# A change to a kernel

A Trainium2 kernel in raw Bass. Each change is traced through the code before it is run; then its result is given, and at the end why.

## The inputs

From the reference program:

~~~python
kernel_name = 'mk_prb_d4_jaxref_r8_68fd24'
~~~

The reference program's inputs, by name, type and shape:

~~~text
L0_attn_x: float32 [1, 1024, 256]
L0_attn_wq: float32 [256, 256]
L0_attn_wk: float32 [256, 256]
L0_attn_wv: float32 [256, 256]
L0_attn_wo: float32 [256, 256]
L0_attn_fq1_w: float32 [16, 16]
L0_attn_fq1_b: float32 [16]
L0_attn_fq2_w: float32 [16, 16]
L0_attn_fq2_b: float32 [16]
L0_attn_fk1_w: float32 [16, 16]
L0_attn_fk1_b: float32 [16]
L0_attn_fk2_w: float32 [16, 16]
L0_attn_fk2_b: float32 [16]
L0_attn_norm_w: float32 [16]
L0_ffn_gate_cp: float32 [2033]
L0_ffn_up_cp: float32 [2033]
L0_ffn_down_cp: float32 [2033]
L1_attn_wq: float32 [256, 2048]
L1_attn_wk: float32 [256, 2048]
L1_attn_wv: float32 [256, 2048]
L1_attn_wo: float32 [2048, 256]
L1_ffn_gate_w: float32 [256, 7]
L1_ffn_expert_bias: float32 [7]
L1_ffn_shared_w1: float32 [1, 256, 256]
L1_ffn_shared_w2: float32 [1, 128, 256]
L1_ffn_routed_w1: float32 [7, 256, 256]
L1_ffn_routed_w2: float32 [7, 128, 256]
L2_attn_Wi: float32 [256, 256]
L2_attn_Wf: float32 [256, 256]
L2_attn_Wg: float32 [256, 256]
L2_attn_Wo: float32 [256, 256]
L2_attn_g_norm_weight: float32 [256]
L2_ffn_weight: float32 [256, 256]
L2_ffn_bias: float32 [256]
L3_attn_W_in: float32 [256, 256]
L3_attn_b_in: float32 [256]
L3_attn_W_gx: float32 [8, 32, 16]
L3_attn_b_gx: float32 [8, 16]
L3_attn_W_ga: float32 [8, 32, 16]
L3_attn_b_ga: float32 [8, 16]
L3_attn_a_real: float32 [128]
L3_attn_a_imag: float32 [128]
L3_attn_W_out: float32 [256, 256]
L3_attn_b_out: float32 [256]
L3_ffn_w_gate_up: float32 [2048, 256]
L3_ffn_w_proj: float32 [256, 1024]
~~~

## The kernel

This version passes the check below. Parts that the changes do not touch are left out, as marked.

~~~python
import numpy as np
from contextlib import ExitStack
import concourse.bass as bass
from concourse import mybir
F32 = mybir.dt.float32
F32R = mybir.dt.float32r
BF16 = mybir.dt.bfloat16
U8 = mybir.dt.uint8
I32 = mybir.dt.int32
ALU = mybir.AluOpType
ACT = mybir.ActivationFunctionType
AX = mybir.AxisListType
P = 128
T, D = 1024, 256
NT = T // P
KD = D // P
BW = 512
NB = T // BW
TPB = BW // P
# ... lines 20 to 33 left out
H1, DH = 16, 128
WINDOW = 128
SC1 = float(DH) ** -0.5
ER = 7
E1 = ER + 1
CAP = T // ER
ROUNDS, REST = CAP // 8, CAP % 8
SLOTS = ER * CAP
LEAD = 80
EXP_W = KD * D + D
SPLIT = H1 - 2
assert LEAD < CAP <= 2 * LEAD and SLOTS < T and 2 * CAP <= BW and ROUNDS // 2 + 1 < SPLIT - 2
assert ROUNDS % 2 == 0 and REST and ROUNDS // 2 < H1
# ... lines 47 to 63 left out
ALL = slice(None)
C_ID, C_CAUSAL, C_BD, C_WIN, C_ONE = 0, 128, 256, 384, 640
C_PAR = 768
C_OFF = 770
C_32ND = 771
C_COS = 772
# ... lines 70 to 79 left out
def build(nc, dram, out):
    ctx = ExitStack()
    with ctx:
# ... lines 83 to 87 left out
        xT = sb("xT", KD * T)[:, :].rearrange("p (k t) -> p k t", k=KD)
        const = sb("const", C_COS)[:, :]
# ... lines 90 to 96 left out
        minus_half = sb("minus_half", TPB)[:, :]
# ... lines 98 to 109 left out
        ident = const[:, C_ID:C_ID + P]
        causal = const[:, C_CAUSAL:C_CAUSAL + P]
        bdmask = const[:, C_BD:C_BD + P]
        winmask = const[:, C_WIN:C_WIN + 2 * P]
        ones = const[:, C_ONE:C_ONE + P]
# ... lines 115 to 129 left out
        def group(ready, bank=None):
# ... lines 131 to 153 left out
        ln_var, ln_inv, xn_ready, xT_ready, x_added = (
            sem("ln_var"), sem("ln_inv"), sem("xn_ready"), sem("xT_ready"), sem("x_added"))
# ... lines 156 to 158 left out
        kpar_ready, ktok_ready, st_ready, kv_read, kvbd_ready = (
            sem("kpar_ready"), sem("ktok_ready"), sem("st_ready"), sem("kv_read"), sem("kvbd_ready"))
# ... lines 161 to 194 left out
        idx_ready, rows_cleared, scattered, xg_loaded, combined = (
            sem("idx_ready"), sem("rows_cleared"), sem("scattered"), sem("xg_loaded"), sem("combined"))
        gathered = [sem(f"gathered{q}") for q in range(2 * NB)]
# ... lines 198 to 202 left out
        xg_rows = nc.dram_tensor("xg_rows", (T, D), F32, kind="Internal").ap()
        y_rows = nc.dram_tensor("y_rows", (SLOTS + 1, D), F32, kind="Internal").ap()
# ... lines 205 to 209 left out
        m.at = hid0_at + NI * T
# ... lines 211 to 222 left out
        k0 = m.grid(KD, T)
# ... lines 224 to 226 left out
        kpar = [m.grid(KD, T) for _ in range(2)]
# ... lines 228 to 243 left out
        xn1 = m.grid(NT, D)
# ... lines 245 to 252 left out
        qsin = m.grid(4, BW)
        S1_at = m.at
        S1 = m.grid(NT, 2 * P)
        pT1 = m.cols(NT * 2 * P).rearrange("p (t s q) -> p t s q", t=NT, s=2)
        oT1 = [z.cols(T) for _ in range(2)]
        rsum, rinv, nmax = m.cols(NT), m.cols(NT), m.cols(NT)
        aff = m.grid(NT, ER)
        beats_at = m.at
        beats = m.cols(ER * NT * ER).rearrange("p (o t e) -> p o t e", o=ER, t=NT)
        route = Carve(arena1, beats_at)
        ktab, kwt, kown = route.grid(NT, ER), route.grid(NT, ER), route.grid(NT, ER)
        dest, wtok, miss = route.grid(2, NT), route.grid(2, NT), route.grid(2, NT)
        idx = route.cols(2 * NT).bitcast(I32)
        rank, picked, score = m.grid(NT, ER), m.grid(NT, ER), m.grid(NT, ER)
        top8 = m.cols(8)[0:ER, :]
        m.at += m.at % 2
        y_at = m.at
        affT, sT0, wT1, sT = m.cols(T)[0:ER, :], m.cols(T)[0:ER, :], m.cols(T)[0:ER, :], m.cols(T + 8)[0:ER, :]
        y = Carve(arena1, y_at)
        yg, rhid = y.grid(ER, 2 * D), [y.cols(CAP) for _ in range(3)]
        assert y.at <= m.at
        qraw = m.grid(4, BW)
        xg = xT.rearrange("p k t -> p (k t)").rearrange("p (t d) -> p t d", t=NT)
        got = [xg, xn1]
        xgT = m.grid(KD, T)
        esilu, ehid = [xgT[:, n, :].rearrange("p (a c) -> p a c", a=2) for n in range(2)]
        EXP_A = 4 * EXP_W + KD * D
        wr = [m.cols(EXP_A), Carve(arena1).cols(ER * EXP_W - EXP_A)]
        def expert(e, at, n):
            at += e * EXP_W
            return wr[0][:, at:at + n] if at < EXP_A else wr[1][:, at - EXP_A:at - EXP_A + n]
        w1s, w2s = wv1, wqk[:, 0:D]
        w1s2 = [z.cols(KD * D) for _ in range(2)]
        w2s2 = [z.cols(D) for _ in range(2)]
        shid2 = [z.cols(T) for _ in range(2)]
        m = Carve(arena)
        xn2 = m.grid(NT, D)
        fa, fneg, isil, o2, osq2, gsil, z2 = (m.grid(KD, T) for _ in range(7))
        bwT = m.grid(KD, D)
        bwt = m.grid(2, D)
        bw_alpha = m.cols(2)
        ms2 = m.grid(3, NT)
        m = Carve(arena)
        xn3 = m.grid(NT, D)
# ... lines 297 to 317 left out
        for b in range(NB):
            g_xT[0][b] = groups(xT_ready, KD)
            for mm in range(4):
                g_raw0[mm][b] = group(raw0_ready)
# ... lines 322 to 325 left out
        g_f = {}
        for kind in (1, 0):
            for b in range(NB):
                seconds, firsts = groups(f2_ready, KD), groups(f1_ready, KD)
                for half in range(KD):
                    g_f[kind, b, half] = (seconds[half], firsts[half])
# ... lines 332 to 346 left out
        HEAD0 = dict(uses=list(uses), added=counts[x_added], left=list(left_by))
# ... lines 348 to 356 left out
        before = list(uses)
# ... lines 358 to 364 left out
        HEAD1 = dict(uses=[HEAD0["uses"][b] + uses[b] - before[b] for b in range(8)], added=HEAD0["added"] + len(g_s2), left=list(left_by))
        for b in range(8):
            uses[b] += PER_HEAD[b] * (H1 - SPLIT) - (b in (2, 3))
        counts[x_added] += 4 * (H1 - SPLIT)
        left_by = [(rope_half, 4 * H1 - 1), (rope_half, 4 * H1), (smax_ready, 4 * H1 - 1), (smax_ready, 4 * H1)]
# ... lines 370 to 399 left out
        def given_back(sem_of, n, last_of_block):
            b, q = divmod(n, NI)
# ... lines 402 to 404 left out
        def _(sp):
            sp.dma_start(x[:, 0:TPB, :], dram["x"][:, 0:TPB, :]).then_inc(x_loaded, 16)
            sp.dma_start(x[:, TPB:NT, :], dram["x"][:, TPB:NT, :]).then_inc(x_rest, 16)
# ... lines 408 to 418 left out
            sp.dma_start(y_rows[SLOTS:SLOTS + 1, :], kvbd[0:1, 0, :]).then_inc(rows_cleared, 16)
            sp.wait_ge(x_added, HEAD0["added"])
# ... lines 421 to 442 left out
            sp.dma_start(xg, xg_rows.rearrange("(t p) d -> p t d", p=P)).then_inc(xg_loaded, 16)
            sp.dma_start(wr[1], dram["wr"][:, EXP_A:]).then_inc(wr_loaded, 16)
            sp.wait_ge(wv_split, H1 // 2)
            sp.dma_start(w1s, dram["w1s"]).then_inc(w1s_loaded, 16)
            sp.wait_ge(wqk_split, H1)
# ... lines 448 to 461 left out
        def _(pe):
# ... lines 463 to 465 left out
            def turn_xn(layer, xn, b):
                for k in range(KD):
                    g = g_xT[layer][b][k]
                    reuse(g)
                    for tt in range(TPB):
                        t = b * TPB + tt
# ... lines 472 to 486 left out
            def tok(t):
                return slice(t * P, (t + 1) * P)
# ... lines 489 to 496 left out
            def spline(c):
                pe.wait_ge(spl_x, c + 1)
                for s in range(2):
                    for w in range(3):
                        reuse(g_spl[c][w][s])
                    for w in range(3):
                        mine = slice(w * SPG, (w + 1) * SPG)
# ... lines 504 to 506 left out
            for b in range(NB):
# ... lines 508 to 511 left out
                for mm in range(4):
                    base = (A_Q, A_K)[mm // KD] + (mm % KD) * P
                    wide(g_raw0[mm][b], lambda k: lA[:, base + k * D:base + k * D + P], xT, b)
# ... lines 515 to 520 left out
            def features(kind, b):
                for n in range(2):
                    at = A_BD + (2 * kind + 1 - n) * P
                    for half in range(KD):
                        reuse(g_f[kind, b, half][n])
                    for i in range(4):
                        rows_in = slice(32 * i, 32 * i + 32)
                        for half in range(KD):
                            j, g = (i + half) % 4, g_f[kind, b, half][n]
                            last = pe.matmul(g.ps[32 * j:32 * j + 32, :], lA[rows_in, at + 32 * i:at + 32 * i + 32],
                                             raw0[rows_in, KD * kind + half, b * BW:(b + 1) * BW], start=True, stop=True)
                            if i == 3:
                                last.then_inc(g.full_sem, 1)
            for mm in range(4):
                for b in range(NB):
                    pe.wait_ge(*g_raw0[mm][b].ready)
            for kind in (1, 0):
                for b in range(NB):
                    features(kind, b)
            pe.wait_ge(*g_f[1, NB - 1, KD - 1][1].ready)
            for p in range(NT // 2):
                g = g_ktok[p]
                reuse(g)
                for tt in range(2):
                    for k in range(KD):
                        last = pe.transpose(g.ps[:, tt * D + k * P:tt * D + (k + 1) * P], k0[:, k, tok(2 * p + tt)], ident)
                last.then_inc(g.full_sem, 1)
            def scores0(c):
                for g in g_s0[c]:
                    reuse(g)
                for a in range(4):
                    half, par = divmod(a, 2)
                    for j, g in enumerate(g_s0[c]):
                        last = pe.matmul(g.ps[:, a * P:(a + 1) * P], kpar[par][32 * j:32 * j + 32, half, tok(c)],
                                         q0[32 * j:32 * j + 32, half, tok(c)], start=True, stop=True)
                        if a == 3:
                            last.then_inc(g.full_sem, 1)
            def gate_up0(c, b, n):
                wide(g_gu0[c][b][n], lambda k: V[n][:, k * I0 + c * P:k * I0 + (c + 1) * P], xT, b)
            def values0(c):
                g = g_o0[c]
                pe.wait_ge(vpar_ready, c + 1)
                for j in range(4):
                    pe.wait_ge(*g_s0[c][j].ready)
                for half in range(KD):
                    for par in range(2):
                        for j in range(4):
                            at = half * P + 32 * j
                            last = pe.matmul(g.ps[32 * j:32 * j + 32, tok(half)], vpar[c % 2][:, par, at:at + 32], st0[c % 2][:, j, 2 * half + par, :],
# ... lines 570 to 578 stand in the diff
                gate_up0(c, 0, 0)
                gate_up0(c, 0, 1)
                if c < NT - 1:
                    g = g_kv0[c]
                    reuse(g)
                    for k in range(KD):
                        last = pe.matmul(g.ps[:, tok(k)], ktok[:, c, tok(k)], v0[:, c, tok(k)], start=True, stop=True)
                    last.then_inc(g.full_sem, 1)
                gate_up0(c, 1, 0)
                g = g_o0[c]
                reuse(g)
                if c > 0:
                    pe.wait_ge(kvbd_ready, c + 1)
                    for k in range(KD):
                        pe.matmul(g.ps[:, tok(k)], kvbd[:, c, tok(k)], q0[:, k, tok(c)], start=(k == 0), stop=False,
                                  skip_group_check=True)
                values0(c).then_inc(g.full_sem, 1)
                gate_up0(c, 1, 1)
# ... lines 597 to 607 left out
            for b in range(NB):
                turn_xn(1, xn1, b)
# ... lines 610 to 616 left out
            def project_qk(h, j, pair=None):
                mm, b = 1 - j % 2, j // 2
# ... lines 619 to 624 left out
                split_product(ps[j % 2], [(cut(parts(wqk2), ALL, tok(mm * KD + k)), cut(parts(xT1), ALL, k, slice(b * BW, (b + 1) * BW)))
# ... lines 626 to 637 left out
            def scores(h, gs):
                for g in gs:
# ... lines 640 to 642 left out
                    for tt in range(2):
# ... lines 644 to 647 left out
                        for i in range(4):
                            rows_out, at = slice(32 * i, 32 * i + 32), tt * 2 * P + 32 * i
# ... lines 650 to 652 left out
            def turn_probs(h, g, base):
                pe.wait_ge(exp_done, h * 4 + (g + 1))
                if g < 2:
                    pe.wait_ge(x_added, h * 4 + (base["added"] - 1 + g))
# ... lines 657 to 664 left out
            def weigh_values(h, pair, c, g, base):
                mine = slice(c * DH, (c + 1) * DH)
                pe.wait_ge(pT_ready, h * 4 + (g + 1))
                if g % 2 == 0:
                    pe.wait_ge(*base["left"][6 + g // 2])
                    pe.wait_ge(x_added, h * 4 + (base["added"] - 3 + g // 2))
                if g == 0:
                    pe.wait_ge(v1_ready, pair * 4 + 4)
                for tt in range(2):
                    t = 2 * g + tt
                    if t:
                        pe.matmul(ps[6 + g // 2][:, tok(t % TPB)], v1[:, t - 1, mine], pT1[:, t, 0, :], start=True, stop=False)
                    last = pe.matmul(ps[6 + g // 2][:, tok(t % TPB)], v1[:, t, mine], pT1[:, t, 1, :], start=(t == 0), stop=True)
# ... lines 678 to 735 left out
            for b in range(NB):
                g = g_sT[b]
                reuse(g)
                for tt in range(TPB):
                    last = pe.transpose(g.ps[0:ER, tok(tt)], score[:, b * TPB + tt, :], ident)
# ... lines 741 to 766 left out
            def shared_in(b):
                pe.wait_ge(w1s_split, 1)
                for n, g in enumerate(g_s1[b]):
                    reuse(g)
                    split_product(g.ps, [(cut(parts(w1s2), ALL, tok(k * KD + n)), cut(parts(xT1), ALL, k, slice(b * BW, (b + 1) * BW)))
# ... lines 772 to 791 left out
            for b in range(NB):
                for k in range(KD):
                    g = g_tx[b][k]
                    reuse(g)
                    for tt in range(TPB):
                        last = pe.transpose(g.ps[:, tok(tt)], xg[:, b * TPB + tt, tok(k)], ident)
# ... lines 798 to 813 left out
            for left in HEAD1["left"][0:4]:
                pe.wait_ge(*left)
            head(H1 // 2 - 1, 0, True, True, HEAD1, beside=shared_out)
            head(H1 // 2 - 1, 1, False, False, HEAD1)
            def turn_ternary(ns):
                for n in ns:
# ... lines 820 to 822 left out
                    for s in range(8):
                        if n < 4:
                            k, r = divmod(s, 4)
# ... lines 826 to 837 left out
            for b in range(NB):
                turn_xn(2, xn2, b)
# ... lines 840 to 866 left out
            def hidden_of(n):
                b, q = divmod(n, NI)
# ... lines 869 to 875 left out
            for b in range(NB):
# ... lines 877 to 883 left out
                for half in range(KD):
                    g = g_xh3[b][half]
                    reuse(g)
                    split_product(g.ps, [(cut(parts(win3), ALL, tok(k * KD + half)), cut(parts(xT3), ALL, k, slice(b * BW, (b + 1) * BW)))
# ... lines 888 to 898 left out
            def collect(n):
                b, q = divmod(n, NI)
# ... lines 901 to 922 left out
            def sum_squares(b):
# ... lines 924 to 927 left out
                for m, (part, weight) in enumerate(((sum3, const[:, C_32ND:C_32ND + 1]), (hsq3[n % RING3], ones[:, 0:1]))):
                    for tt in range(TPB):
                        last = pe.matmul(g.ps[:, tt:tt + 1], part[:, tok(tt)], weight, start=(m == 0 and tt == 0),
                                         stop=(m == 1 and tt == TPB - 1), skip_group_check=True)
# ... lines 932 to 968 left out
        def _(act):
            act.dma_start(const, dram["const"]).then_inc(const_loaded, 16)
# ... lines 971 to 977 left out
            def first_cubics(c, after=lambda w: None):
                for w in range(3):
                    g = g_spl[c][w][0]
                    act.wait_ge(*g.full)
                    act.activation(V[w][:, c * BW:(c + 1) * BW], g.ps, ACT.Copy).then_inc(g.ready_sem, 1)
                    after(w)
            def cast_ternary(n):
                if n == 0:
                    act.wait_ge(raw_loaded, 16)
                act.activation(w16[:, n * I0:(n + 1) * I0], raw3[:, n * I0:(n + 1) * I0], ACT.Copy).then_inc(w16_cast, 1)
            def keep_v0(p):
                g = g_v0[p]
                act.wait_ge(*g.full)
                act.activation(v0[:, 2 * p:2 * p + 2, :], g.ps.rearrange("p (t d) -> p t d", t=2), ACT.Copy).then_inc(g.ready_sem, 1)
            for b in range(NB):
                keep_xT(0, [b])
                for mm in range(4):
# ... lines 995 to 1005 stand in the diff
                g = g_f[kind, b, half][0]
                act.wait_ge(*g.full)
                if n >= 2:
                    act.wait_ge(f1_ready, n - 1)
                if kind == 0:
                    act.activation(f2s[:, n % 2, :], g.ps, ACT.Identity, scale=DK0 ** -0.5, bias=small[:, 8:9]).then_inc(g.ready_sem, 1)
                else:
                    act.activation(f2s[:, n % 2, :], g.ps, ACT.Identity, bias=lA[:, A_COL + 3:A_COL + 4]).then_inc(g.ready_sem, 1)
            for p in range(NT // 2):
                g = g_ktok[p]
                act.wait_ge(*g.full)
                act.activation(ktok[:, 2 * p:2 * p + 2, :], g.ps.rearrange("p (t d) -> p t d", t=2), ACT.Copy).then_inc(g.ready_sem, 1)
            act.wait_ge(const_loaded, 16)
            act.activation(ident16, ident, ACT.Copy).then_inc(id16_ready, 1)
            act.wait_ge(col3, 1)
            k = step(act.activation(small[:, 1:2], small[:, 0:1], ACT.Exp, scale=-1.0), act_done)
            act.wait_ge(act_done, k)
# ... lines 1023 to 1044 left out
            for b in range(NB):
                for k in range(KD):
                    g, at = g_xT[1][b][k], slice(b * BW, (b + 1) * BW)
# ... lines 1048 to 1159 left out
            head(H1 // 2 - 1, 0, True, False, HEAD1)
            head(H1 // 2 - 1, 1, False, False, HEAD1)
            def keep_ternary(ns):
                for n in ns:
# ... lines 1164 to 1171 left out
            for b in range(NB):
                keep_xT(2, [b])
                for half in range(KD):
                    g, at = g_gate2[0][half][b], slice(b * BW, (b + 1) * BW)
# ... lines 1176 to 1214 left out
            def keep_hidden(n):
                act.wait_ge(*g_gu3[n][1].ready)
                if n >= RING3:
                    b, q = divmod(n - RING3, NI)
# ... lines 1219 to 1271 left out
        def _(dve):
# ... lines 1273 to 1276 left out
            def measure(tiles):
                for t in tiles:
                    step(dve.bn_stats(stats[:, t, :], x[:, t, :]), dve_done)
            def normalise(layer, xn, b):
                after(counts[dve_done])
                for t in range(b * TPB, (b + 1) * TPB):
                    k = step(dve.bn_aggr(mv[:, t, :], stats[:, t, :]), dve_done)
                after(k)
                inv = slice(b * TPB, (b + 1) * TPB)
                dve.tensor_scalar(lnw[:, inv], mv[:, inv, 1], EPS, None, ALU.add).then_inc(ln_var, 1)
                dve.wait_ge(ln_inv, NB * layer + b + 2)
                for t in range(b * TPB, (b + 1) * TPB):
                    dve.tensor_scalar(xn[:, t, :], x[:, t, :], mv[:, t, 0:1], lnw[:, t:t + 1], ALU.subtract, ALU.mult).then_inc(xn_ready, 1)
            def add_pair(g, p):
                dve.wait_ge(*g.full)
                dve.tensor_tensor(x[:, 2 * p:2 * p + 2, :], x[:, 2 * p:2 * p + 2, :],
                                  g.ps.rearrange("p (t d) -> p t d", t=2), ALU.add).then_inc(g.ready_sem, 1)
            def x_is(value):
                dve.wait_ge(x_added, value)
            dve.wait_ge(x_loaded, 16)
            measure(range(TPB))
            normalise(0, xn0, 0)
            dve.wait_ge(x_rest, 16)
            measure(range(TPB, NT))
            normalise(0, xn0, 1)
            dve.wait_ge(spline_loaded, 48)
            for c in range(SPB // BW):
                at = slice(c * BW, (c + 1) * BW)
                dve.tensor_tensor(win[0:SPH, at], win[0:SPH, at], phase[0:SPH, at], ALU.mult).then_inc(spl_x, 1)
            def second_cubics(c):
                for w in range(3):
                    g = g_spl[c][w][1]
                    dve.wait_ge(*g.full)
                    dve.wait_ge(*g_spl[c][w][0].ready)
                    dve.copy_predicated(V[w][:, c * BW:(c + 1) * BW], smask[:, w // 2, c * BW:(c + 1) * BW], g.ps).then_inc(g.ready_sem, 1)
            def sum_ternary(n):
                dve.wait_ge(w16_cast, n + 1)
                return step(dve.tensor_reduce(tern_s[:, n * I0 // GRP:(n + 1) * I0 // GRP], tern_part(n), AX.X, ALU.add,
                                              apply_absolute_value=True), dve_done)
# ... lines 1316 to 1323 stand in the diff
            after(k)
            chain(dve.tensor_scalar(tern_s16, tern_s[:, 0:TG], 1.0 / GRP, None, ALU.mult))
            chain(dve.tensor_scalar(tern_s[:, TG:2 * TG], tern_s16, BF16_1E8, None, ALU.max))
# ... lines 1327 to 1332 stand in the diff
                dve.wait_ge(*g2.ready)
                dst = (q0, k0)[kind][:, half, b * BW:(b + 1) * BW]
# ... lines 1335 to 1344 stand in the diff
            dve.memset(small[:, 7:8], float(np.pi / 2))
            dve.memset(small[:, 9:10], TINY)
            dve.memset(small[:, 10:11], EPS).then_inc(eps_ready, 1)
            k1 = step(dve.tensor_scalar(small[:, 3:4], lD[:, D_COL + 4:D_COL + 5], 0.0, None, ALU.max), dve_done)
            k2 = step(dve.tensor_scalar(small[:, 6:7], lD[:, D_COL + 5:D_COL + 6], float(1 / (2 * np.pi)), None, ALU.mult), dve_done)
            areal = lD[:, D_COL + 4:D_COL + 5]
            dve.scalar_tensor_tensor(out=small[:, 0:1], in0=areal, scalar=-1.0, in1=areal, op0=ALU.mult, op1=ALU.max).then_inc(col3, 1)
            def hidden0(c, b):
                g1, g = g_gu0[c][b]
                dve.wait_ge(*g.full)
                dve.wait_ge(*g1.ready)
                dve.tensor_tensor(hid0[:, c, b * BW:(b + 1) * BW], g.ps, silu0[:, (c * NB + b) % 2, :], ALU.mult).then_inc(g.ready_sem, 1)
            for c in range(NT):
                for j in range(4):
                    g = g_s0[c][j]
                    dve.wait_ge(*g.full)
                    dve.tensor_tensor(st0[c % 2][:, j, :, :], g.ps.rearrange("p (a c) -> p a c", a=4),
                                      causal.unsqueeze(1).to_broadcast([P, 4, P]), ALU.mult).then_inc(g.ready_sem, 1)
                hidden0(c, 0)
                if c < NT - 1:
# ... lines 1365 to 1370 left out
                    dve.tensor_tensor(kvbd[:, c + 1, :], kvbd[:, c, :], kvtmp, ALU.add).then_inc(kvbd_ready, 1)
# ... lines 1372 to 1379 left out
            chain(dve.tensor_tensor(small[:, 3:4], small[:, 3:4], small[:, 2:3], ALU.add))
            step(dve.tensor_scalar(small[:, 4:5], small[:, 3:4], -8.0, None, ALU.mult), dve_done)
            dve.tensor_scalar(small[:, 5:6], small[:, 3:4], -16.0, None, ALU.mult).then_inc(col3, 1)
            for p, g in enumerate(g_sum0):
                both = slice(2 * p, 2 * p + 2)
# ... lines 1385 to 1390 left out
            for p in range(NT // 2):
                x_is(p + 1)
                add_pair(g_wo0[p], p)
                x_is(g_wo0[p].ready[1])
                measure((2 * p, 2 * p + 1))
                if p % 2:
                    normalise(1, xn1, p // 2)
            for n in range(NB * KD):
                b, k = divmod(n, KD)
                g, at = g_xT[1][b][k], slice(b * BW, (b + 1) * BW)
# ... lines 1401 to 1412 left out
            def rotate(h, j):
                dst_b = j // 2
                at = slice(dst_b * BW, (dst_b + 1) * BW)
# ... lines 1416 to 1418 left out
                dve.tensor_tensor(qsin[0:64, j, :], ps[j % 2][64:128, :], sinT[64:128, at], ALU.mult)
                dve.tensor_tensor(qsin[64:128, j, :], ps[j % 2][0:64, :], sinT[0:64, at], ALU.mult).then_inc(rope_half, 1)
            def row_max(h, g, base=HEAD0):
                dve.wait_ge(bank_full[2 + g % 2], h * 2 + (base["uses"][2 + g % 2] + g // 2 + 1))
                hold()
                for tt in range(2):
                    t = 2 * g + tt
                    lo = P if t == 0 else 0
                    last = dve.tensor_tensor_reduce(S1[:, t, lo:], ps[2 + g % 2][:, tt * 2 * P + lo:(tt + 1) * 2 * P], winmask[:, lo:],
                                                    -SC1, 3.0e38, ALU.add, ALU.min, nmax[:, t:t + 1])
                last.then_inc(smax_ready, 1)
            def rest_of_oT(h, b):
                dve.wait_ge(oT1_hi, h * 2 + (b + 1))
                at = slice(b * BW, (b + 1) * BW)
                dve.tensor_tensor(oT1[1][:, at].bitcast(F32R), ps[6 + b], oT1[0][:, at], ALU.subtract).then_inc(oT1_ready, 1)
            def add_head(h, p, base):
                bank = OUT1[p]
                dve.wait_ge(bank_full[bank], h * PER_HEAD[bank] + (base["uses"][bank] + PER_HEAD[bank]))
                dve.wait_ge(x_added, h * 4 + (base["added"] + p - 3))
                for tt in range(2):
                    t = 2 * p + tt
                    last = dve.scalar_tensor_tensor(out=x[:, t, :], in0=ps[bank][:, tt * D:(tt + 1) * D], scalar=rinv[:, t:t + 1],
                                                    in1=x[:, t, :], op0=ALU.mult, op1=ALU.add)
# ... lines 1442 to 1447 left out
            def weigh_tokens():
# ... lines 1449 to 1452 left out
                chain(dve.tensor_tensor_scan(affT, sT0, sT0, 0.0, ALU.add, ALU.max))
                dve.scalar_tensor_tensor(out=sT[:, 0:T], in0=affT, scalar=const[0:ER, C_OFF:C_OFF + 1], in1=sT0,
                                         op0=ALU.add, op1=ALU.mult).then_inc(wsel_ready, 1)
            def find_rows():
                dve.wait_ge(bank_full[0], TURNED)
                step(dve.tensor_copy(kwt, ps[0][:, 0:NT * ER].rearrange("p (t e) -> p t e", t=NT)), dve_done)
                k = step(dve.tensor_copy(ktab, ps[0][:, NT * ER:2 * NT * ER].rearrange("p (t e) -> p t e", t=NT)), dve_done)
                after(k)
                dve.sem_inc(wcol_ready, 1)
                chain(dve.tensor_reduce(dest[:, 0, :], ktab, AX.X, ALU.max))
                chain(dve.tensor_reduce(dest[:, 1, :], ktab, AX.X, ALU.add))
                chain(dve.tensor_tensor(dest[:, 1, :], dest[:, 1, :], dest[:, 0, :], ALU.subtract))
                chain(dve.tensor_tensor(kown, ktab, dest[:, 0, :].unsqueeze(2).to_broadcast([P, NT, ER]), ALU.is_equal))
                chain(dve.tensor_tensor(kown, kwt, kown, ALU.mult))
                chain(dve.tensor_tensor(kwt, kwt, kown, ALU.subtract))
                step(dve.tensor_reduce(wtok[:, 0, :], kown, AX.X, ALU.add), dve_done)
                step(dve.tensor_reduce(wtok[:, 1, :], kwt, AX.X, ALU.add), dve_done)
# ... lines 1470 to 1479 stand in the diff
                    if more:
                        rotate(h + 1, g - 2)
                    if g == 2:
                        beside()
                if choose:
                    choose[0]()
# ... lines 1486 to 1495 stand in the diff
                    rest_of_oT(h, b)
                if more:
                    row_max(h + 1, 0, base)
                    row_max(h + 1, 1, base)
# ... lines 1500 to 1509 stand in the diff
            dve.memset(beats, 0.0).then_inc(beats_clear, 1)
            dve.wait_ge(*g_aff.full)
            dve.tensor_copy(aff, g_aff.ps[:, 0:NT * ER].rearrange("p (t e) -> p t e", t=NT)).then_inc(g_aff.ready_sem, 1)
            dve.wait_ge(*g_aff.ready)
            dve.wait_ge(beats_clear, 1)
            for o in range(ER):
                if o:
                    k = step(dve.tensor_tensor(beats[:, o, :, 0:o], aff[:, :, o:o + 1].to_broadcast([P, NT, o]), aff[:, :, 0:o], ALU.is_gt), dve_done)
                if o < ER - 1:
                    k = step(dve.tensor_tensor(beats[:, o, :, o + 1:], aff[:, :, o:o + 1].to_broadcast([P, NT, ER - 1 - o]), aff[:, :, o + 1:], ALU.is_ge), dve_done)
            after(k)
            chain(dve.tensor_reduce(rank, beats.rearrange("p o t e -> p t e o"), AX.X, ALU.add))
            chain(dve.tensor_scalar(picked, rank, 2.0, None, ALU.is_lt))
            step(dve.tensor_tensor(score, aff, picked, ALU.mult), dve_done)
            chain(dve.tensor_scalar(rank, picked, 1.0, None, ALU.subtract))
            dve.tensor_tensor(score, score, rank, ALU.add).then_inc(score_ready, 1)
            dve.memset(sT[:, T:], PAD)
            row_max(0, 0)
            row_max(0, 1)
            for b in range(NB):
                g = g_sT[b]
                dve.wait_ge(*g.full)
                at = slice(b * BW, (b + 1) * BW)
# ... lines 1533 to 1553 left out
                    g = g_r2[e - 2]
                    dve.wait_ge(*g.full)
                    dve.tensor_copy(yg[0:LEAD, e - 2, :], g.ps[0:LEAD, :]).then_inc(g.ready_sem, 1)
            g = g_r2[ER - 2]
            dve.wait_ge(*g.full)
            dve.tensor_copy(yg[0:LEAD, ER - 2, :], g.ps[0:LEAD, :]).then_inc(g.ready_sem, 1)
            for b in range(NB):
                g1, g = g_s1[b][1], g_s1[b][0]
                dve.wait_ge(*g.full)
                dve.wait_ge(*g1.ready)
                dve.tensor_tensor(ehid[:, b, :], g.ps, esilu[:, b, :], ALU.mult).then_inc(g.ready_sem, 1)
            for b in range(NB):
                at = slice(b * BW, (b + 1) * BW)
                dve.wait_ge(ehid_hi, b + 1)
                dve.tensor_tensor(shid2[1][:, at].bitcast(F32R), ehid[:, b, :], shid2[0][:, at], ALU.subtract).then_inc(ehid_ready, 1)
            def add_shared():
                for p in range(NT // 2):
                    x_is(g_s2[p].ready[1] - 1)
# ... lines 1572 to 1585 stand in the diff
            chain(dve.tensor_scalar(bwt, bw, 0.0, 2.0, ALU.is_ge, ALU.mult))
            for o in range(KD):
                k = step(dve.tensor_scalar(bwt[:, o, :], bwt[:, o, :], -1.0, bw_alpha[:, o:o + 1], ALU.add, ALU.mult), dve_done)
            after(k)
            chain(dve.tensor_tensor(bwt, bwt, bw, ALU.subtract))
            dve.tensor_tensor(bw, bwt, bw, ALU.add).then_inc(bw_ready, 1)
            for half in range(KD):
                dve.wait_ge(*g_gate2[1][half][NB - 1].ready)
                chain(dve.tensor_tensor(isil[:, half, :], isil[:, half, :], fneg[:, half, :], ALU.mult))
                chain(dve.tensor_tensor_scan(o2[:, half, :], fa[:, half, :], isil[:, half, :], 0.0, ALU.mult, ALU.add))
                dve.tensor_tensor(osq2[:, half, :], o2[:, half, :], o2[:, half, :], ALU.mult).then_inc(scan_sq, 1)
            dve.wait_ge(bias2_added, 1)
            for p in range(NT // 2):
                x_is(g_ffn2[p].ready[1] - 1)
                add_pair(g_ffn2[p], p)
            for half in range(KD):
                dve.wait_ge(*g_gate2[2][half][NB - 1].ready)
                dve.scalar_tensor_tensor(out=z2[:, half, :], in0=o2[:, half, :], scalar=lB[:, B_GW + half:B_GW + half + 1], in1=gsil[:, half, :],
                                         op0=ALU.mult, op1=ALU.mult).then_inc(z2_ready, 1)
            dve.wait_ge(*g_ms2.full)
            dve.tensor_scalar(ms2[:, 0, :], g_ms2.ps[:, 0:NT], 1.0 / D, EPS, ALU.mult, ALU.add).then_inc(g_ms2.ready_sem, 1)
            dve.wait_ge(std2_ready, 1)
            chain(dve.reciprocal(ms2[:, 2, :], ms2[:, 1, :]))
            def add_scaled(g, p, scale):
                dve.wait_ge(*g.full)
                for tt in range(2):
                    t = 2 * p + tt
                    last = dve.scalar_tensor_tensor(out=x[:, t, :], in0=g.ps[:, tt * D:(tt + 1) * D], scalar=scale[:, t:t + 1], in1=x[:, t, :],
                                                    op0=ALU.mult, op1=ALU.add)
                last.then_inc(g.ready_sem, 1)
            def rest_of_xT3(b):
                for k in range(KD):
                    g, at = g_xT[3][b][k], slice(b * BW, (b + 1) * BW)
                    dve.wait_ge(xT_hi, NB * KD + KD * b + k + 1)
                    dve.tensor_tensor(xT3[1][:, k, at].bitcast(F32R), g.ps, xT3[0][:, k, at], ALU.subtract).then_inc(g.ready_sem, 1)
            for p in range(NT // 2):
                if p == 3:
                    rest_of_xT3(0)
                x_is(g_wo2[p].ready[1] - 1)
                add_scaled(g_wo2[p], p, ms2[:, 2, :])
                x_is(g_wo2[p].ready[1])
                measure((2 * p, 2 * p + 1))
                if p % 2:
                    normalise(3, xn3, p // 2)
# ... lines 1630 to 1641 left out
            def whole(dst, src):
                return dve.tensor_scalar(dst, src, ROUND, ROUND, ALU.add, ALU.subtract)
            def times(dst, a, b):
                return step(dve.tensor_tensor(dst, a, b, ALU.mult), dve_done)
            def mean_square(b):
                g = g_ms3[b]
                dve.wait_ge(*g.full)
                dve.tensor_scalar(ms3[:, 0, b * TPB:(b + 1) * TPB], g.ps[:, 0:TPB], 1.0 / I0, EPS3, ALU.mult, ALU.add).then_inc(g.ready_sem, 1)
            def add_ffn(b):
                dve.wait_ge(std3_ready, b + 1)
                for p, g in enumerate(g_down3[b]):
                    x_is(g.ready[1] - 1)
# ... lines 1654 to 1660 left out
            step(dve.tensor_tensor_scan(theta, rst3, tau, 0.0, ALU.mult, ALU.add), dve_done)
# ... lines 1662 to 1665 left out
            chain(dve.tensor_tensor_scan(turns[:, 2, :], ones[:, 0:NCH], turns[:, 1, :], 0.0, ALU.mult, ALU.add))
# ... lines 1667 to 1671 left out
            chain(dve.tensor_tensor(chunks, chunks, turns[:, 3, :].unsqueeze(2).to_broadcast([P, NCH, CH]), ALU.add))
# ... lines 1673 to 1692 left out
            dve.tensor_tensor(c3[10], c3[10], c3[11], ALU.add).then_inc(cplx, 1)
# ... lines 1694 to 1697 left out
            step(dve.tensor_tensor(gr, gr, c3[6], ALU.add), dve_done)
            dve.wait_ge(cplx_act, 5)
            dve.scalar_tensor_tensor(out=c3[10], in0=c3[10], scalar=1.0, in1=c3[9], op0=ALU.add, op1=ALU.add).then_inc(cplx, 1)
# ... lines 1701 to 1718 left out
            k = step(dve.tensor_tensor(xi, xi, c3[3], ALU.add), dve_done)
# ... lines 1720 to 1722 left out
            step(dve.tensor_tensor_scan(c3[6], mag, xr, 0.0, ALU.mult, ALU.add), dve_done)
            hidden(9)
            k = step(dve.tensor_tensor_scan(c3[12], mag, xi, 0.0, ALU.mult, ALU.add), dve_done)
# ... lines 1726 to 1736 left out
            dve.tensor_tensor(c3[8], c3[8], c3[10], ALU.add).then_inc(h3_ready, 1)
# ... lines 1738 to 1740 left out
            for p in range(NT // 2 - 1):
                x_is(g_out3[p].ready[1] - 1)
# ... lines 1743 to 1745 left out
            x_is(g_out3[-1].ready[1] - 1)
            add_pair(g_out3[-1], NT // 2 - 1)
        @block.gpsimd
        def _(pool):
            def chain(ins):
                pool.wait_ge(pool_done, step(ins, pool_done))
            def inverse_deviations(layer):
                for b in range(NB):
                    pool.wait_ge(ln_var, NB * layer + b + 1)
                    pool.tensor_tensor(lnw[:, b * TPB:(b + 1) * TPB], lnw[:, b * TPB:(b + 1) * TPB], minus_half, ALU.pow).then_inc(ln_inv, 1)
# ... lines 1756 to 1769 left out
            for n in range(6):
# ... lines 1771 to 1776 left out
                pool.tensor_tensor(w, w, t0, ALU.add).then_inc(tern_ready, 1)
# ... lines 1778 to 1780 left out
            def turn_qk(h, js, base=HEAD0):
                for j in js:
                    at = slice((j // 2) * BW, (j // 2 + 1) * BW)
# ... lines 1784 to 1789 left out
                    pool.tensor_tensor((kT1, qT1)[j % 2][:, at], qraw[:, j, :], qsin[:, j, :], ALU.add).then_inc(qk_ready, 1)
            def rest_of_wqk(h):
                pool.wait_ge(wqk_hi, h + 1)
                rest(wqk2, wqk).then_inc(wqk_split, 1)
            def rest_of_wv(pair):
                pool.wait_ge(wv_hi, pair + 1)
                rest(wv2, wv1.rearrange("p (k c) -> p k c", k=KD)).then_inc(wv_split, 1)
            def rest_of_wo(h):
                pool.wait_ge(wo_hi, h + 1)
                rest(wo2p, wo1).then_inc(wo_split, 1)
            inverse_deviations(1)
            pool.wait_ge(cs_loaded, 32)
            rest_of_wqk(0)
            rest_of_wv(0)
            turn_qk(0, range(4))
            rest_of_wqk(1)
            def send_rows(ns):
                for n in ns:
                    pool.indirect_dma_start(xg_rows, bass.IndirectOffsetOnAxis(idx[:, n:n + 1], 0), xn1[:, n % NT, :], None,
                                            bounds_check=SLOTS - 1, oob_is_err=False).then_inc(scattered, 16)
# ... lines 1810 to 1816 stand in the diff
                rest_of_wo(h)
                turn_qk(h + 1, (2, 3), base)
            with pool.Fori(0, SPLIT // 2 - 2) as i:
                for c in range(2):
                    beside_head(i * 2 + c)
                    rest_of_wqk(i * 2 + (c + 2))
                    if c == 0:
                        rest_of_wv(i + 1)
            SENDS = {SPLIT - 3: (range(0, 3), range(3, 5)), SPLIT - 2: (range(5, 8), range(8, 10)), SPLIT - 1: (range(10, 14), range(14, 16))}
            for h in range(SPLIT - 4, SPLIT):
                if h == SPLIT - 3:
                    pool.wait_ge(rows_cleared, 32)
                    pool.wait_ge(idx_ready, 1)
                early, later = SENDS.get(h, ((), ()))
                send_rows(early)
                beside_head(h, between=lambda: send_rows(later))
                rest_of_wqk(h + 2)
                if h % 2 == 0:
                    rest_of_wv(h // 2 + 1)
            pool.wait_ge(w1s_hi, 1)
            rest(w1s2, w1s).then_inc(w1s_split, 1)
            pool.wait_ge(w2s_hi, 1)
# ... lines 1839 to 1847 stand in the diff
            pool.tensor_tensor(x, x, bias2.unsqueeze(1).to_broadcast([P, NT, D]), ALU.add).then_inc(bias2_added, 1)
            pool.wait_ge(win3_hi, 1)
            rest(win3, lD[:, D_IN:D_IN + KD * D]).then_inc(win3_split, 1)
            pool.wait_ge(scan_sq, KD)
            pool.tensor_tensor(osq2[:, 0, :], osq2[:, 0, :], osq2[:, 1, :], ALU.add).then_inc(osq_summed, 1)
            inverse_deviations(3)
            pool.wait_ge(xn_ready, 4 * NT)
            pool.wait_ge(bias3_loaded, 16)
            pool.tensor_tensor(x, x, bias3.unsqueeze(1).to_broadcast([P, NT, D]), ALU.add).then_inc(bias3_added, 1)
            for b in range(NB):
                mine = slice(b * TPB, (b + 1) * TPB)
                pool.wait_ge(*g_ms3[b].ready)
                pool.tensor_tensor(ms3[:, 2, mine], ms3[:, 0, mine], minus_half, ALU.pow).then_inc(std3_ready, 1)
def halves(w):
    k, n = w.shape
    return w.reshape(k // P, P, n).transpose(1, 0, 2).reshape(P, -1)
def spline_plan():
# ... lines 1865 to 1884 left out
def kernel(**inputs):
# ... lines 1886 to 1898 left out
    const = np.zeros((P, C_COS), f32)
    r = np.arange(P)
    const[:, C_ID:C_ID + P] = np.eye(P)
    const[:, C_CAUSAL:C_CAUSAL + P] = r[:, None] <= r[None, :]
    const[:, C_BD:C_BD + P] = r[:, None] // DK0 == r[None, :] // DK0
    const[:, C_WIN:C_WIN + P] = np.where(r[None, :] > r[:, None], 0, -1e30)
    const[:, C_WIN + P:C_WIN + 2 * P] = np.where(r[None, :] <= r[:, None], 0, -1e30)
    const[:, C_ONE:C_ONE + P] = 1
    const[:, C_OFF] = r * CAP
    const[:, C_32ND] = 1 / 32
    const[:, C_PAR] = r // DK0 % 2 == 0
    const[:, C_PAR + 1] = r // DK0 % 2 == 1
# ... lines 1911 to 1924 left out
    qk = np.stack([a[f"L1_attn_{w}"].reshape(KD, P, H1, DH).transpose(2, 1, 0, 3) for w in ("wq", "wk")], 2)
    wv = a["L1_attn_wv"].reshape(KD, P, H1 // 2, 2 * DH).transpose(2, 1, 0, 3)
# ... lines 1927 to 1933 left out
    for w in ("W_gx", "W_ga"):
# ... lines 1935 to 1937 left out
        for n in range(nb):
            k, j = divmod(n, nb // KD)
# ... lines 1940 to 1944 left out
    arrays = {
        "x": a["L0_attn_x"].reshape(NT, P, D).transpose(1, 0, 2),
        "const": const, "cossin": cossin, "rst": rst, "bias2": bias2, "bias3": bias3,
# ... lines 1948 to 1951 left out
        "qk": qk.reshape(H1, P, -1), "wv": wv.reshape(H1 // 2, P, -1), "wo": a["L1_attn_wo"].reshape(H1, P, D),
# ... lines 1953 to 1956 left out
    dram = {k[3:]: nc.dram_tensor(k, v.shape, mybir.dt.from_np(v.dtype), kind="ExternalInput").ap()
            for k, v in arrays.items()}
    out = nc.dram_tensor("out", (NT, P, D), F32, kind="ExternalOutput").ap()
    build(nc, dram, out)
    got = run_bass_kernel_spmd(nc, [arrays], core_ids=[0]).results[0]["out"]
    return got.reshape(1, T, D)
~~~

## The check

Each version is built for the chip and then run in the instruction-level simulator with its race detector on. The run must end, and the outputs must be finite and agree with the reference within bounds. A version can fail by a data race, a semaphore race, a deadlock, NaN or inf, wrong values, a read of memory that it has not written, or a refusal by the build. The simulator fills memory that was never written with NaN and refuses most reads of bytes that still belong to an earlier tile.

## Change 1, to the kernel above

~~~diff
--- before.py
+++ after.py
@@ -570,9 +570,11 @@
                                              start=(c == 0 and half == 0 and par == 0), stop=(half == KD - 1 and par == 1), skip_group_check=True)
                 return last
             pe.wait_ge(*g_f[0, NB - 1, KD - 1][1].ready)
-            pe.wait_ge(kpar_ready, 2 * KD)
+            pe.wait_ge(kpar_ready, 4)
             pe.wait_ge(*g_ktok[-1].ready)
             for c in range(NT):
+                if c == TPB:
+                    pe.wait_ge(kpar_ready, 8)
                 scores0(c)
                 if c == 0:
                     pe.wait_ge(*g_spl[-1][-1][1].ready)
@@ -995,11 +997,15 @@
                     g = g_raw0[mm][b]
                     act.wait_ge(*g.full)
                     act.activation(raw0[:, mm, b * BW:(b + 1) * BW], g.ps, ACT.Copy).then_inc(g.ready_sem, 1)
+                    if b and mm >= 2:
+                        cast_ternary(mm - 2)
                 first_cubics(b)
             for b in range(NB):
                 keep_v0(2 * b)
+                cast_ternary(2 + 2 * b)
                 keep_v0(2 * b + 1)
-                first_cubics(NB + b, lambda w: cast_ternary(3 * b + w))
+                cast_ternary(3 + 2 * b)
+                first_cubics(NB + b)
             act.wait_ge(w16_cast, 6)
             act.wait_ge(b2q_ready, 1)
             for n, (kind, b, half) in enumerate(g_f):
@@ -1316,8 +1322,8 @@
             dve.wait_ge(mask_loaded, 16)
             for c in range(SPB // BW):
                 second_cubics(c)
-                if c >= 2:
-                    for n in range(3 * (c - 2), 3 * (c - 1)):
+                if c < 3:
+                    for n in (2 * c, 2 * c + 1):
                         k = sum_ternary(n)
             dve.wait_ge(lA_rest, 16)
             dve.tensor_scalar(small[:, 8:9], lA[:, A_COL + 1:A_COL + 2], DK0 ** -0.5, None, ALU.mult).then_inc(b2q_ready, 1)
@@ -1327,6 +1333,12 @@
             step(dve.tensor_scalar(tern_s[:, 2 * TG:3 * TG], tern_s[:, TG:2 * TG], 0.5 + 2.0 ** -9, None, ALU.mult), dve_done)
             dve.tensor_scalar(tern_s[:, 3 * TG:4 * TG], tern_s[:, TG:2 * TG], -0.5 - 2.0 ** -9, None, ALU.mult).then_inc(tern_sum, 1)
             dve.wait_ge(tern_sum, 1)
+            def keep_parity(b, ns):
+                at = slice(b * BW, (b + 1) * BW)
+                for n in ns:
+                    half, par = divmod(n, 2)
+                    dve.wait_ge(*g_f[1, b, half][1].ready)
+                    dve.tensor_scalar(kpar[par][:, half, at], k0[:, half, at], const[:, C_PAR + par:C_PAR + par + 1], None, ALU.mult).then_inc(kpar_ready, 1)
             for n, (kind, b, half) in enumerate(g_f):
                 g2, g = g_f[kind, b, half]
                 dve.wait_ge(*g.full)
@@ -1335,10 +1347,10 @@
                 bias = A_COL + 2 * kind
                 dve.scalar_tensor_tensor(out=dst, in0=g.ps, scalar=lA[:, bias:bias + 1], in1=f2s[:, n % 2, :],
                                          op0=ALU.add, op1=ALU.mult).then_inc(g.ready_sem, 1)
-            dve.wait_ge(*g_f[1, NB - 1, KD - 1][1].ready)
-            for half in range(KD):
-                for par in range(2):
-                    dve.tensor_scalar(kpar[par][:, half, :], k0[:, half, :], const[:, C_PAR + par:C_PAR + par + 1], None, ALU.mult).then_inc(kpar_ready, 1)
+                if kind == 0:
+                    keep_parity(0, [n - 4])
+            keep_parity(1, range(4))
+            dve.wait_ge(kpar_ready, 8)
             dve.wait_ge(*g_ktok[-1].ready)
             dve.memset(kvbd[:, 0, :], 0.0).then_inc(kvbd_ready, 1)
             dve.wait_ge(lD_loaded, 16)
@@ -1470,10 +1482,13 @@
                 chain(dve.tensor_scalar(miss, dest, 0.0, float(SLOTS + 1), ALU.is_equal, ALU.mult))
                 chain(dve.scalar_tensor_tensor(out=dest, in0=dest, scalar=-1.0, in1=miss, op0=ALU.add, op1=ALU.add))
                 dve.tensor_copy(idx.rearrange("p (s t) -> p s t", s=2), dest).then_inc(idx_ready, 1)
-            def add_rows(s, t):
-                dve.wait_ge(gathered[(s * NT + t) // TPB], TPB * 16)
-                dve.scalar_tensor_tensor(out=x[:, t, :], in0=got[s][:, t, :], scalar=wtok[:, s, t:t + 1], in1=x[:, t, :],
-                                         op0=ALU.mult, op1=ALU.add).then_inc(combined, 1)
+            def add_rows(t):
+                dve.wait_ge(gathered[t // TPB], 2 * TPB * 16)
+                for s in range(2):
+                    dve.scalar_tensor_tensor(out=x[:, t, :], in0=got[s][:, t, :], scalar=wtok[:, s, t:t + 1], in1=x[:, t, :],
+                                             op0=ALU.mult, op1=ALU.add).then_inc(combined, 1)
+                    if s == 0:
+                        dve.wait_ge(combined, 2 * t + 1)
             def head(h, more=True, choose=(), base=HEAD0, last=False, beside=lambda: None):
                 for g in (2, 3):
                     row_max(h, g, base)
@@ -1486,10 +1501,6 @@
                 if more:
                     rotate(h + 1, 2)
                     rotate(h + 1, 3)
-                if last:
-                    x_is(4 * h + base["added"])
-                    for t in range(NT):
-                        add_rows(0, t)
                 dve.wait_ge(exp_done, h * 4 + 4)
                 dve.reciprocal(rinv, rsum).then_inc(rinv_ready, 1)
                 for b in range(NB):
@@ -1500,10 +1511,19 @@
                 if choose:
                     choose[1]()
                 dve.wait_ge(rinv_ready, h + 1)
+                if last:
+                    x_is(4 * h + base["added"])
                 for p in range(4):
                     if last:
-                        dve.wait_ge(combined, 2 * p + 2)
+                        add_rows(2 * p)
+                        add_rows(2 * p + 1)
+                        dve.wait_ge(combined, 4 * p + 4)
                     add_head(h, p, base)
+                    if last:
+                        x_is(4 * h + base["added"] + p + 1)
+                        measure((2 * p, 2 * p + 1))
+                        if p % 2:
+                            normalise(2, xn2, p // 2)
             dve.wait_ge(cs_loaded, 32)
             for j in range(4):
                 rotate(0, j)
@@ -1572,14 +1592,6 @@
                     add_pair(g_s2[p], p)
             head(SPLIT, base=HEAD1, beside=add_shared)
             head(H1 - 1, more=False, base=HEAD1, last=True)
-            x_is(4 * H1 + HEAD1["added"])
-            for p in range(NT // 2):
-                for t in (2 * p, 2 * p + 1):
-                    add_rows(1, t)
-                dve.wait_ge(combined, NT + 2 * p + 2)
-                measure((2 * p, 2 * p + 1))
-                if p % 2:
-                    normalise(2, xn2, p // 2)
             dve.wait_ge(lB_loaded, 16)
             chain(dve.tensor_reduce(bw_alpha, bw, AX.X, ALU.add, apply_absolute_value=True))
             step(dve.tensor_scalar(bw_alpha, bw_alpha, 1.0 / D, None, ALU.mult), dve_done)
@@ -1810,7 +1822,7 @@
             def fetch_rows(ns):
                 for n in ns:
                     pool.indirect_dma_start(got[n // NT][:, n % NT, :], None, y_rows, bass.IndirectOffsetOnAxis(idx[:, n:n + 1], 0),
-                                            bounds_check=SLOTS, oob_is_err=False).then_inc(gathered[n // TPB], 16)
+                                            bounds_check=SLOTS, oob_is_err=False).then_inc(gathered[n % NT // TPB], 16)
             def beside_head(h, base=HEAD0, between=lambda: None):
                 turn_qk(h + 1, (0, 1), base)
                 between()
@@ -1839,9 +1851,11 @@
             rest(w2s2, w2s).then_inc(w2s_split, 1)
             beside_head(SPLIT, HEAD1)
             pool.wait_ge(y_stored, ER * 32)
-            fetch_rows(range(0, NT))
+            fetch_rows(range(0, TPB))
             rest_of_wo(H1 - 1)
-            fetch_rows(range(NT, 2 * NT))
+            fetch_rows(range(NT, NT + TPB))
+            fetch_rows(range(TPB, NT))
+            fetch_rows(range(NT + TPB, 2 * NT))
             inverse_deviations(2)
             pool.wait_ge(xn_ready, 3 * NT)
             pool.wait_ge(bias2_loaded, 16)
~~~

### Trace

**Step 1. Hunks in order.**
- PE: the `kpar_ready` wait goes from 2*KD = 4 before all `scores0` to 4 before c = 0, plus 8 at c = TPB = 4.
- ACT: `cast_ternary` 0 and 1 move into the `raw0` loop (b = 1, mm = 2, 3). Casts 2 to 5 follow the four `keep_v0` calls. Touches raw3, w16, w16_cast.
- DVE: `sum_ternary(2c, 2c+1)` for c < 3 replaces three per c for c >= 2.
- DVE: new `keep_parity(b, ns)` writes kpar by block, with 8 increments of kpar_ready instead of 4. Block 0 goes into the g_f loop, block 1 after it, then a wait for 8.
- DVE: `add_rows(t)` does both s and waits `gathered[t // TPB]` for 2*TPB*16 = 128.
- DVE `head(last)`: `add_rows`, `add_head`, `measure` and `normalise(2, xn2, ...)` are fused per p. The block after the last head goes.
- Pool: gathers count on `gathered[n % NT // TPB]`, and the fetch order becomes 0-3, 8-11, 4-7, 12-15.

**Step 2. kpar counts.** g_f's order is kind 1 (n = 0..3), then kind 0 (n = 4..7), from `for kind in (1, 0)`. At n = 4, `keep_parity(0, [0])` gives half 0, par 0; n = 5 gives (0,1); n = 6 gives (1,0); n = 7 gives (1,1). So kpar_ready 4 means columns 0..511 of every half and par. `keep_parity(1, range(4))` brings it to 8. All eight come from one strict FIFO engine, so 4 cannot be reached by block 1's increments. PE c = 0..3 reads `tok(c)`, at most column 511; c = 4 waits for 8. Writes of block 1 under PE reads of block 0 hit disjoint columns.

**Step 3. Is k0 ready when it is read?** `dve.wait_ge(*g_f[1, b, half][1].ready)` names the firsts group, whose f1_ready increment sits on the DVE instruction that writes k0 (`.then_inc(g.ready_sem, 1)`). For b = 0 it is f1_ready 1 or 2, met by n = 4; for b = 1 it is 3 or 4. The Trainium skill warns that the DVE drain does not protect a same-engine read after write; this semaphore wait does. The operand `const[:, C_PAR + par]` is a [P,1] fp32 scalar in SBUF, as before. Const was loaded long earlier, because PE transposes used `ident` to make the xT from which raw0 and k0 come.

**Step 4. Does the loop deadlock between DVE and ACT?** ACT at n waits f1_ready >= n - 1; DVE's n-th result gives n + 1. The parity writes wait only on earlier DVE work, so no cycle appears. Whether kpar shares bytes with raw0, still being read for kind 0, depends on carve lines left out. The printed `m.at = hid0_at + NI*T` puts k0 and kpar behind the hid0 region.

**Step 5. Casts and sums, first trip.** After `second_cubics(0)` DVE waits w16_cast 1, then 2. ACT gives these at b = 1, mm = 2 and 3, before `first_cubics(1)`. Could DVE now hold a PSUM bank that PE needs for raw0 of b = 1? DVE has already emptied spline 0. Its next emptying, `second_cubics(1)`, waits `g_spl[1][w][0].ready`, which ACT gives only in `first_cubics(1)`, after cast 1. So the new wait delays nothing that could have gone earlier.

Middle trip: sums 2, 3 need casts 2, 3, after `keep_v0(0)` and `keep_v0(1)` and before `first_cubics(2)`; the same argument holds. Last: sums 4, 5 need casts 4, 5, before `first_cubics(3)`. All six n are covered, and `k` is sum 5's step at `after(k)`. Cast 0 still has `act.wait_ge(raw_loaded, 16)`; the line that issues this load is left out.

**Step 6. Gathers.** Fetches n = 0..3 and 8..11 count on gathered[0]: 8 * 16 = 128. Fetches 4..7 and 12..15 count on gathered[1]: 128. DVE waits for 128, the full sum, so partial completions of several DMAs cannot pass for it; that is the trap the Trainium skill's DMA page describes, and it only bites below the total. Row t of both got[0] and got[1] has landed when `add_rows(t)` passes. The xn1 fetches still follow `y_stored` and `rest_of_wo(H1 - 1)`.

**Step 7. combined and x.** t = 0: s = 0 gives 1, wait 1, s = 1 gives 2. t = 3: 7, wait 2*3+1 = 7, then 8. t = 7: 15, then 16. Before `add_head` p the wait is 4p + 4: 4, 8, 12, 16, matching. `x_is(4*h + base["added"])` orders the first read of x after head 14. After `add_head` p, x_added is 4h + added + p + 1, which the next `x_is` asks before `measure`. For p = 3 this equals the removed `4*H1 + added`.

**Step 8. Does normalise(2, ·, 0) inside the head hang?** It waits ln_inv from Pool, which first must pass `rest_of_wo(15)`. `add_head(15, 0)` already needed PE's output with the split wo of head 15, so Pool has passed it. What remains are gathers already free to run, then `ln_var`. Pool's bias2 add waits xn_ready 24, after both normalise calls, so x is no longer read.

**Step 9. xn2 written early.** xn2 starts at arena's base. wr[1] (5376 - 3584 = 1792 columns) starts at arena1's base, consistent with xn1 lying there. If xn2 covers xn1, rows 0..3 are consumed (combined 8) before `normalise(2, xn2, 0)` at p = 1; rows 4..7 are untouched until p = 3. The removed code also normalised block 0 before adding rows 4..7 of got[1].

**Step 10. got[0] is xT.** `xg = xT.rearrange(...)`: tile t holds columns 256t..256t+255. If ACT's `keep_xT(2, [0])` writes xT, k = 1 of block 0 covers columns 1024..1535, tiles 4 and 5. Formerly all `add_rows(0, t)` preceded any layer 2 normalise; now tiles 4 and 5 are read at p = 2, after block 0's xn2 is out. What holds ACT back? PE reaches `turn_xn(2, xn2, 0)` only after head 15 and `turn_ternary`, and each group does `reuse(g)`. `turn_probs` waits x_added at added - 1 + g for g < 2, so its two banks are those of p = 2 and 3; banks 6 and 7 are those of p = 0 and 1. A ternary or xT group in the p = 2 or 3 bank makes PE wait for `add_head` 2 or 3, which follows `add_rows(4)` and `(5)`. The bank numbers stand in lines left out. If the groups go round the banks and ternary takes at least four first, the order holds. This stays open but unproven as a fault.

**Step 11. Weighing.** Every printed count agrees, and no wait cycle was found. The riskiest access is ACT's layer 2 write of xT against DVE's late reads of xg tiles 4 and 5; PE's in-order `reuse` of head 15's output banks (x_added) is the line likely to close it. No printed line shows a failure, so a pass is forecast, with a data race as the main alternative.

Verdict before the run: it passes the check (chance of passing: 62 in 100).

### Result

The version failed with a data race.

~~~text
RaceCondition: Single-core race (core 0)
WRITE(xT) without proper synchronization with prior op READ(xT) which is DVE instruction #878, but this WRITE is only synchronized with DVE instructions through #877.
Prior Instruction I-5079 : DVE TensorScalarPtr wait:S[gathered1]>=128 out=[dt.float32@x_set+1024:[[2048, 128], [1, 256]]] in=[dt.float32@xT_set+1024:[[2048, 128], [1, 256]], dt.float32@arena1_set+15884:[[28120, 128], [1, 1]], dt.float32@x_set+1024:[[2048, 128], [1, 256]]] op0=AluOpType.mult reverse0=False op1=AluOpType.add reverse1=False apply_transpose=False is_tensor_scalar_addr=False is_scalar_tensor_tensor=True is_tensor_tensor_scan=False negate_second_output=False  update:S[combined]++1
Current Instruction I-3851 : ACT Activation wait:S[bank1_full]>=25 out=[dt.float32@xT_set+1024:[[2048, 128], [1, 512]]] in=[dt.float32@bank1_set:[[512, 128], [1, 512]], 0, 1, 0] func=ActivationFunctionType.Copy  update:S[xT_ready]++1
~~~

## Trying a fix

Step 10 left this open. ACT's layer 2 copy into `xT` columns 1024..1535 is ordered only through DVE #877, while #878 reads tile 4 of `xg`. ACT must wait until tiles 4 and 5 are added: `combined` 12, which DVE itself awaits at p = 2.

~~~diff
--- before.py
+++ after.py
@@ -1176,4 +1176,5 @@
                         act.activation(pr_T[:, :, (n - 4) * P:(n - 3) * P].bitcast(F32R), ps16.rearrange("p (q d) -> p q d", q=NI), ACT.Copy).then_inc(g.ready_sem, 1)
             keep_ternary(range(4))
+            act.wait_ge(combined, 12)
             for b in range(NB):
                 keep_xT(2, [b])
~~~

At `combined` 12 both rows of tiles 0 to 5 are read, so both block 0 copies are safe; block 1 follows `normalise(2, xn2, 1)`, after every `add_rows`. DVE reaches 12 without layer 2 work from ACT, so no wait cycle appears. The remaining risk is that layer 2 buffers filled by ACT share bytes with `rinv` or `wtok`, which `add_head` and `add_rows` still read; their offsets are partly left out. A pass is likelier. Chance of passing: 80 in 100.

The patched version passed the check.

The run confirms that ACT's wait for `combined` 12 orders its copies after the reads of tiles 4 and 5, which cures the race; the patched version was not run on a chip. The copy of columns 0..511, which needs only tiles 0 and 1, now waits too, so that overlap is given up. That block 1's copies follow `normalise(2, xn2, 1)` is likely, but rests partly on left-out PE lines.

## Why change 1 failed

Deciding rule, from the message and the code: a buffer that is read after the signal that releases its overwriter needs some other wait that holds the overwriter back. Before the change, head 15 ran every `add_rows(0, t)` ahead of any layer 2 normalise, so the release of xn2 also covered these reads.

A chip could be harmed (timing not run): the Trainium skill's architecture page says that engines run in parallel unless a semaphore orders them. In the printed lines the gather into tile 4 is first awaited by the DVE step that reads it, so it could also land on top of ACT's new xT.

The trace in hindsight. Step 10 named the right pair, then let it go on "If the groups go round the banks and ternary takes at least four first, the order holds". Step 11 promoted that to "the line likely to close it". No printed line gives the banks of those groups.

The message gives ACT's copy bank 1 and an order with DVE only through #877, so no group up to it made PE wait for `add_head` 2 or 3, and the condition of step 10 did not hold. `project_qk` and `rotate` use `ps[j % 2]`, so bank 1 carries projections, and head 15 runs with `more=False`. Step 10's own arithmetic ties the waits on head 15's p = 2 and 3 output to the `turn_probs` banks, which are not shown to include bank 1. The signal that DVE is printed to give for block 0's xn2 is `xn_ready`, before `add_rows(4)`; PE's wait on it is in lines left out.

Step 10 also omitted the gather's own write to `xT`. Step 6 checked that the rows had landed, but not that `xT` stayed theirs. In the patched version the wait for `combined` 12 covers both, since DVE awaits the gathers before it adds the rows.

To carry over. When separate passes over tiles are fused into one loop, list every buffer a later trip still reads, under any name, and find the wait that holds back its next writer once an earlier trip signals. A writer released by block 0 may cover tiles of block 1 when the two views divide the buffer differently.
